# A change to a kernel

A Trainium2 kernel in Tile. Each change is traced through the code before it is run; then its result is given, and at the end why.

## The reference

~~~python
import numpy as np
import jax
import jax.numpy as jnp
def _softmax(x, axis=-1):
    return jax.nn.softmax(x, axis=axis)
def _gelu(x):
    return jax.nn.gelu(x, approximate=True)
def _silu(x):
    return jax.nn.silu(x)
def _sigmoid(x):
    return jax.nn.sigmoid(x)
def _layernorm(x, axis=-1, eps=1e-05):
    m = jnp.mean(x, axis=axis, keepdims=True)
    v = jnp.var(x, axis=axis, keepdims=True)
    return (x - m) / jnp.sqrt(v + eps)
def _scatter_add(tgt, idx, src, axis=0):
    return tgt.at[idx].add(src)
def _segment_sum(src, seg, n):
    return jax.ops.segment_sum(src, seg, n)
kernel_name = 'mk_seq_postln_d1_jaxref_r8_7f11da'
def setup_inputs(seed: int=0):
    np.random.seed(seed)
    _w = jnp.asarray
    def _L0_attn_setup():
        import jax, jax.numpy as jnp
        import numpy as np
        B, S, E, H = (2, 256, 256, 16)
        D = E // H
        NEG = -1e+30
        def alibi_slopes(n_heads):
            return jnp.asarray(2.0 ** (-8.0 * np.arange(1, n_heads + 1) / n_heads), dtype=jnp.float32)
        key = jax.random.key(seed)
        ks = jax.random.split(key, 5)
        sc = 0.02
        return {'x': jax.random.normal(ks[0], (B, S, E), dtype=jnp.float32), 'Wq': jax.random.normal(ks[1], (E, E), dtype=jnp.float32) * sc, 'Wk': jax.random.normal(ks[2], (E, E), dtype=jnp.float32) * sc, 'Wv': jax.random.normal(ks[3], (E, E), dtype=jnp.float32) * sc, 'Wo': jax.random.normal(ks[4], (E, E), dtype=jnp.float32) * sc, 'bo': jnp.zeros((E,), dtype=jnp.float32)}
    _L0_attn_in = _L0_attn_setup()
    def _L0_ffn_setup():
        import jax, jax.numpy as jnp
        import numpy as np
        H = 256
        E = 64
        I = 64
        SI = 64
        TOP_K = 8
        B, T = (2, 64)
        key = jax.random.key(seed)
        ks = jax.random.split(key, 8)
        s = 0.02
        return {'h': jax.random.normal(ks[0], (B, T, H), jnp.float32), 'gate_w': jax.random.normal(ks[1], (E, H), jnp.float32) * s, 'gu_w': jax.random.normal(ks[2], (E, 2 * I, H), jnp.float32) * s, 'dp_w': jax.random.normal(ks[3], (E, H, I), jnp.float32) * s, 'sh_gate_w': jax.random.normal(ks[4], (SI, H), jnp.float32) * s, 'sh_up_w': jax.random.normal(ks[5], (SI, H), jnp.float32) * s, 'sh_down_w': jax.random.normal(ks[6], (H, SI), jnp.float32) * s, 'sh_gate1_w': jax.random.normal(ks[7], (1, H), jnp.float32) * s}
    _L0_ffn_in = _L0_ffn_setup()
    _d = {'L0_attn_x': _L0_attn_in['x'], 'L0_attn_Wq': _L0_attn_in['Wq'], 'L0_attn_Wk': _L0_attn_in['Wk'], 'L0_attn_Wv': _L0_attn_in['Wv'], 'L0_attn_Wo': _L0_attn_in['Wo'], 'L0_attn_bo': _L0_attn_in['bo'], 'L0_ffn_gate_w': _L0_ffn_in['gate_w'], 'L0_ffn_gu_w': _L0_ffn_in['gu_w'], 'L0_ffn_dp_w': _L0_ffn_in['dp_w'], 'L0_ffn_sh_gate_w': _L0_ffn_in['sh_gate_w'], 'L0_ffn_sh_up_w': _L0_ffn_in['sh_up_w'], 'L0_ffn_sh_down_w': _L0_ffn_in['sh_down_w'], 'L0_ffn_sh_gate1_w': _L0_ffn_in['sh_gate1_w']}
    _x0 = _d['L0_attn_x']
    _d['L0_attn_x'] = jax.random.normal(jax.random.fold_in(jax.random.key(seed), 1), (4, 512, 256), dtype=_x0.dtype)
    del _x0
    return _d
def reference(L0_attn_x, L0_attn_Wq, L0_attn_Wk, L0_attn_Wv, L0_attn_Wo, L0_attn_bo, L0_ffn_gate_w, L0_ffn_gu_w, L0_ffn_dp_w, L0_ffn_sh_gate_w, L0_ffn_sh_up_w, L0_ffn_sh_down_w, L0_ffn_sh_gate1_w):
    def _L0_attn_ref(x, Wq, Wk, Wv, Wo, bo):
        import jax, jax.numpy as jnp
        import numpy as np
        B, S, E, H = (2, 256, 256, 16)
        D = E // H
        NEG = -1e+30
        def alibi_slopes(n_heads):
            return jnp.asarray(2.0 ** (-8.0 * np.arange(1, n_heads + 1) / n_heads), dtype=jnp.float32)
        b, s, e = x.shape
        q = (x @ Wq).reshape(b, s, H, D).transpose(0, 2, 1, 3)
        k = (x @ Wk).reshape(b, s, H, D).transpose(0, 2, 1, 3)
        v = (x @ Wv).reshape(b, s, H, D).transpose(0, 2, 1, 3)
        scores = jnp.einsum('bhqd,bhkd->bhqk', q, k)
        i = jnp.arange(s)[:, None]
        j = jnp.arange(s)[None, :]
        causal = j <= i
        scores = jnp.where(causal[None, None], scores, NEG)
        bias = alibi_slopes(H)[:, None, None] * (j - i).astype(jnp.float32)
        scores = scores + bias[None]
        scores = scores / jnp.sqrt(jnp.float32(D))
        w = jax.nn.softmax(scores, axis=-1)
        ctx = jnp.einsum('bhqk,bhkd->bqhd', w, v).reshape(b, s, e)
        return ctx @ Wo + bo
    def _L0_ffn_ref(h, gate_w, gu_w, dp_w, sh_gate_w, sh_up_w, sh_down_w, sh_gate1_w):
        import jax, jax.numpy as jnp
        import numpy as np
        H = 256
        E = 64
        I = 64
        SI = 64
        TOP_K = 8
        B, T = (2, 64)
        Bb, Tt, Hh = h.shape
        x = h.reshape(Bb * Tt, Hh)
        N = x.shape[0]
        logits = x @ gate_w.T
        topv, topi = jax.lax.top_k(logits, TOP_K)
        rw = jax.nn.softmax(topv.astype(jnp.float32), axis=-1).astype(x.dtype)
        W = jnp.zeros((N, E), x.dtype).at[jnp.arange(N)[:, None], topi].set(rw)
        gu = jnp.einsum('nh,eih->nei', x, gu_w)
        gate, up = (gu[..., :I], gu[..., I:])
        inter = jax.nn.silu(gate) * up
        inter_w = inter * W[:, :, None]
        out = jnp.einsum('nei,ehi->nh', inter_w, dp_w)
        sh_inter = jax.nn.silu(x @ sh_gate_w.T) * (x @ sh_up_w.T)
        sh_out = sh_inter @ sh_down_w.T
        sh_g = jax.nn.sigmoid(x @ sh_gate1_w.T)
        out = out + sh_g * sh_out
        return out.reshape(Bb, Tt, Hh)
    x = L0_attn_x
    x = _layernorm(x + _L0_attn_ref(x, L0_attn_Wq, L0_attn_Wk, L0_attn_Wv, L0_attn_Wo, L0_attn_bo), axis=-1)
    x = _layernorm(x + _L0_ffn_ref(x, L0_ffn_gate_w, L0_ffn_gu_w, L0_ffn_dp_w, L0_ffn_sh_gate_w, L0_ffn_sh_up_w, L0_ffn_sh_down_w, L0_ffn_sh_gate1_w), axis=-1)
    return x
~~~

## The kernel

This version passes the check below. Parts that the changes do not touch are left out, as marked.

~~~python
from contextlib import ExitStack
import concourse.bass as bass
import concourse.tile as tile
from concourse import mybir
from concourse.masks import make_identity
from concourse._compat import with_exitstack
FP = mybir.dt.float32
I32 = mybir.dt.int32
BF = mybir.dt.bfloat16
AF = mybir.ActivationFunctionType
ALU = mybir.AluOpType
AX = mybir.AxisListType
P = 128
HEADS, HD = 16, 16
TOP = 8
NEG = -1.0e30
BIG = 3.0e38
EPS = 1.0e-5
LIMIT = 1.0e30
AFTER = mybir.DependencyInfo(mybir.DependencyClass.Sync, mybir.DependencyReason.DATA)
SLOTS = 112
QUAD = 4
MOVE = 4
LAG = 2
def slope(h):
    return 2.0 ** (-8.0 * (h + 1) / HEADS)
# ... lines 27 to 31 left out
):
    nc = tc.nc
    B, S, E = x.shape
    NT = S // P
    KC = E // P
    NE = gate.shape[2] - 1
    NP = NE // 2
    GUC = 4
    DPC = 8
    const = ctx.enter_context(tc.tile_pool(name="g_const", bufs=1))
    wpool = ctx.enter_context(tc.tile_pool(name="g_wpool", bufs=1))
    xpool = ctx.enter_context(tc.tile_pool(name="g_xpool", bufs=3))
    apool = ctx.enter_context(tc.tile_pool(name="g_apool", bufs=1))
    tpool = ctx.enter_context(tc.tile_pool(name="g_tpool", bufs=2))
    ppool = ctx.enter_context(tc.tile_pool(name="g_ppool", bufs=2))
    small = ctx.enter_context(tc.tile_pool(name="g_small", bufs=4))
    mpool = ctx.enter_context(tc.tile_pool(name="g_mpool", bufs=3))
    dram = ctx.enter_context(tc.tile_pool(name="g_dram", bufs=2, space=bass.MemoryType.DRAM))
    ps_s = ctx.enter_context(tc.tile_pool(name="g_ps_s", bufs=2, space=bass.MemoryType.PSUM))
    ps_a = ctx.enter_context(tc.tile_pool(name="g_ps_a", bufs=2, space=bass.MemoryType.PSUM))
    ps_m = ctx.enter_context(tc.tile_pool(name="g_ps_m", bufs=1, space=bass.MemoryType.PSUM))
    xs = {}
    def load_x(b):
        xs[b] = xpool.tile([P, NT, E], FP, tag="x", name=f"x_{b}")
        nc.sync.dma_start(out=xs[b], in_=x[b].rearrange("(t p) e -> p t e", p=P))
    load_x(0)
    w_sb = {}
    for name, src in (("q", wq), ("k", wk), ("v", wv), ("o", wo)):
        w_sb[name] = wpool.tile([P, KC, E], FP, tag=f"w{name}", name=f"w{name}_sb")
        nc.sync.dma_start(out=w_sb[name], in_=src.rearrange("(c p) n -> p c n", p=P))
    qs = const.tile([P, 4], FP, name="qs")
    nc.sync.dma_start(out=qs, in_=qscale)
    bo_b = const.tile([P, E], FP, name="bo_b")
    nc.sync.dma_start(out=bo_b, in_=bo.to_broadcast([P, E]))
    gate_sb = wpool.tile([P, KC, NE + 1], FP, name="gate_sb")
    nc.sync.dma_start(out=gate_sb, in_=gate)
    gu_sb, dp_sb = [], []
    for c in range(NP // GUC):
        g_t = wpool.tile([P, GUC, KC, 2, P], FP, tag=f"gu{c}", name=f"gu_sb{c}")
        nc.sync.dma_start(out=g_t, in_=gu[:, c * GUC : (c + 1) * GUC])
        gu_sb.append(g_t)
        if c % (DPC // GUC) == 0:
            d = c * GUC // DPC
            d_t = wpool.tile([P, DPC, E], FP, tag=f"dp{d}", name=f"dp_sb{d}")
            nc.sync.dma_start(out=d_t, in_=dp[:, d * DPC : (d + 1) * DPC])
            dp_sb.append(d_t)
    shgu_sb = wpool.tile([P, KC, 2, 64], FP, name="shgu_sb")
    nc.sync.dma_start(out=shgu_sb, in_=shgu)
    shdp_sb = wpool.tile([64, E], FP, name="shdp_sb")
    nc.sync.dma_start(out=shdp_sb, in_=shdp)
    ident = const.tile([P, P], FP, name="ident")
    make_identity(nc, ident)
    dist = const.tile([P, S], FP, name="dist")
# ... lines 85 to 92 left out
    mhalf = const.tile([P, NT], FP, name="mhalf")
    nc.gpsimd.memset(mhalf, -0.5)
    def transpose_in(src, b, what):
        dst = tpool.tile([P, KC, S], FP, tag=what, name=f"{what}_{b}", bufs=2 if what == "x1T" else 1)
        for c in range(KC):
            pt = ps_a.tile([P, S], FP, tag="a", name=f"pt_{what}_{b}_{c}")
            for t in range(NT):
                nc.tensor.transpose(pt[:, t * P : (t + 1) * P], src[:, t, c * P : (c + 1) * P], ident)
            nc.scalar.copy(dst[:, c, :], pt)
        return dst
    def layernorm(r, b, n):
        st = small.tile([P, NT, 6], FP, tag="st", name=f"st{n}_{b}")
        mv = small.tile([P, NT, 2], FP, tag="mv", name=f"mv{n}_{b}")
# ... lines 106 to 108 left out
        ve = small.tile([P, NT], FP, tag="ve", name=f"ve{n}_{b}")
        nc.vector.tensor_scalar(ve, mv[:, :, 1], EPS, None, ALU.add)
        rstd = small.tile([P, NT], FP, tag="rstd", name=f"rstd{n}_{b}")
# ... lines 112 to 117 left out
    def attention(b):
# ... lines 119 to 123 left out
        qT = apool.tile([P, KC, 2, S], FP, tag="qT", name=f"qT_{b}")
        kT = apool.tile([P, KC, S], FP, tag="kT", name=f"kT_{b}")
        for c in range(KC):
            pq = ps_a.tile([P, S], FP, tag="a", name=f"pq_{b}_{c}")
# ... lines 128 to 136 left out
            pk = ps_a.tile([P, S], FP, tag="a", name=f"pk_{b}_{c}")
# ... lines 138 to 144 left out
        va = apool.tile([P, NT, HEADS, HD + 1], FP, tag="va", name=f"va_{b}")
        nc.gpsimd.memset(va[:, :, :, HD : HD + 1], 1.0)
        for t2 in range(0, NT, 2):
            pv = ps_a.tile([P, 2, E], FP, tag="a", name=f"pv_{b}_{t2}")
# ... lines 149 to 160 left out
        cx = apool.tile([P, NT, E], FP, tag="cx", name=f"cx_{b}")
        def scores(c, par, rr, t):
            w = (t + 1) * P
            pr = ppool.tile([P, 2, S], FP, tag="pr", name=f"pr_{b}_{c}_{par}_{rr}_{t}", bufs=3)
            nm = small.tile([P, 2], FP, tag="nm", name=f"nm_{b}_{c}_{par}_{rr}_{t}")
            sc = []
            for j in range(2):
                r0 = 32 * (rr + j)
                s_ps = ps_s.tile([P, S], FP, tag="s", name=f"s_{b}_{c}_{par}_{rr}_{t}_{j}")
# ... lines 170 to 185 left out
        def context(c, par, rr, t, pr):
            w = (t + 1) * P
            prT = ppool.tile([P, 2, S], FP, tag="prT", name=f"prT_{b}_{c}_{par}_{rr}_{t}")
            for j in range(2):
                pt = ps_a.tile([P, S], FP, tag="a", name=f"pt_{b}_{c}_{par}_{rr}_{t}_{j}")
                for kb in range(t + 1):
                    nc.tensor.transpose(
                        pt[:, kb * P : (kb + 1) * P], pr[:, j, kb * P : (kb + 1) * P], ident
                    )
                nc.scalar.copy(prT[:, j, :w], pt[:, :w])
            av = ps_a.tile([P, 2, HD + 1], FP, tag="a", name=f"av_{b}_{c}_{par}_{rr}_{t}")
            for j in range(2):
                h = 8 * c + 2 * (rr + j) + par
                for kb in range(t + 1):
                    nc.tensor.matmul(
                        av[:, j, :], prT[:, j, kb * P : (kb + 1) * P], va[:, kb, h, :],
                        start=(kb == 0), stop=(kb == t),
                    )
            rs = small.tile([P, 2, 1], FP, tag="rs", name=f"rs_{b}_{c}_{par}_{rr}_{t}")
            nc.vector.reciprocal(rs, av[:, :, HD : HD + 1])
            heads = cx[:, t, :].rearrange("p (c r q d) -> p c q r d", c=KC, r=4, q=2, d=HD)
            nc.vector.tensor_tensor(
                heads[:, c, par, rr : rr + 2, :], av[:, :, 0:HD], rs.to_broadcast([P, 2, HD]), ALU.mult
            )
        before = None
# ... lines 211 to 222 left out
        for t2 in range(0, NT, 2):
            po = ps_a.tile([P, 2, E], FP, tag="a", name=f"po_{b}_{t2}")
# ... lines 225 to 234 left out
        pl = ps_a.tile([P, NT, NE + 1], FP, tag="a", name=f"pl_{b}")
# ... lines 236 to 241 left out
        lg = apool.tile([P, NT, NE + 1], FP, tag="lg", name=f"lg_{b}")
        nc.vector.tensor_copy(lg, pl)
        m8 = small.tile([P, NT, TOP], FP, tag="m8", name=f"m8_{b}")
        rest = apool.tile([P, NT, NE], FP, tag="rest", name=f"rest_{b}")
        nmx = small.tile([P, NT], FP, tag="nmx", name=f"nmx_{b}")
        wt = apool.tile([P, NT, NE + 1], FP, tag="wt", name=f"wt_{b}")
# ... lines 248 to 258 left out
        sm = small.tile([P, NT], FP, tag="sm", name=f"sm_{b}")
# ... lines 260 to 268 left out
        pw = ps_a.tile([P, S], FP, tag="a", name=f"pw_{b}")
        for t in range(NT):
            nc.tensor.transpose(pw[: NE + 1, t * P : (t + 1) * P], wt[:, t, :], ident)
        wT = apool.tile([NE + 1, S], FP, tag="wT", name=f"wT_{b}")
        nc.scalar.copy(wT, pw[: NE + 1, :])
        wd = dram.tile([NE + 1, S], FP, tag="wd", name=f"wd_{b}")
# ... lines 275 to 277 left out
    def moe(b):
        x1, x1T, wd = routed.pop(b)
        acc = [ps_m.tile([P, 2, E], FP, tag=f"acc{i}", name=f"acc_{b}_{i}") for i in range(NT // 2)]
        def broadcast(p):
            wb = mpool.tile([P, S], FP, tag="wb", name=f"wb_{b}_{p}", bufs=4)
            for e in range(2 if p < NP else 1):
                nc.sync.dma_start(
                    out=wb[64 * e : 64 * e + 64, :],
                    in_=wd[2 * p + e : 2 * p + e + 1, :].to_broadcast([64, S]),
                )
            return wb
        def up(p, wb):
            m = P if p < NP else 64
            gp = ps_m.tile([P, S], FP, tag="g", name=f"g_{b}_{p}")
            uq = ps_m.tile([P, S], FP, tag="u", name=f"u_{b}_{p}")
            for which, dst in ((0, gp), (1, uq)):
                for kc in range(KC):
                    w = gu_sb[p // GUC][:, p % GUC, kc, which, :] if p < NP else shgu_sb[:, kc, which, :]
                    nc.tensor.matmul(dst[:m, :], w, x1T[:, kc, :], start=(kc == 0), stop=(kc == KC - 1))
            a = mpool.tile([P, S], FP, tag="ma", name=f"ma_{b}_{p}")
            v = mpool.tile([P, S], FP, tag="mv", name=f"mvu_{b}_{p}", bufs=2)
            nc.scalar.activation(a[:m, :], gp[:m, :], AF.Tanh, scale=0.5)
            nc.vector.scalar_tensor_tensor(a[:m, :], a[:m, :], 1.0, gp[:m, :], ALU.add, ALU.mult)
            nc.vector.tensor_tensor(v[:m, :], uq[:m, :], wb[:m, :], ALU.mult)
            nc.vector.tensor_tensor(a[:m, :], a[:m, :], v[:m, :], ALU.mult)
            return a
        def down(p, a):
            m = P if p < NP else 64
            w = dp_sb[p // DPC][:, p % DPC, :] if p < NP else shdp_sb
            for t in range(NT):
                nc.tensor.matmul(
                    acc[t // 2][:, t % 2, :], a[:m, t * P : (t + 1) * P], w,
                    start=(p == 0 and t % 2 == 0), stop=(p == NP), skip_group_check=True,
                )
# ... lines 312 to 326 left out
    for _ in attention(0):
# ... lines 328 to 331 left out
        for p, _ in enumerate(moe(b)):
            while n < (p + 1) * 40 // 31 and next(beside, beside) is not beside:
                n += 1
        for _ in beside:
# ... lines 336 to 353 left out
):
    nc = tc.nc
    fast = ctx.enter_context(ExitStack())
    B, S, E = x.shape
    NT = S // P
    KC = E // P
    NE = gate.shape[2] - 1
    NP = NE // 2
    GUC = 4
    NQ = NE // QUAD
    ROWS = SLOTS * NE
    const = fast.enter_context(tc.tile_pool(name="const", bufs=1))
    wpool = fast.enter_context(tc.tile_pool(name="wpool", bufs=1))
    xpool = fast.enter_context(tc.tile_pool(name="xpool", bufs=1))
    apool = fast.enter_context(tc.tile_pool(name="apool", bufs=1))
    tpool = fast.enter_context(tc.tile_pool(name="tpool", bufs=1))
    ppool = fast.enter_context(tc.tile_pool(name="ppool", bufs=1))
    small = fast.enter_context(tc.tile_pool(name="small", bufs=3))
    mpool = fast.enter_context(tc.tile_pool(name="mpool", bufs=2))
    dram = fast.enter_context(tc.tile_pool(name="dram", bufs=1, space=bass.MemoryType.DRAM))
    ps_a = fast.enter_context(tc.tile_pool(name="ps_a", bufs=2, space=bass.MemoryType.PSUM))
    ps_m = fast.enter_context(tc.tile_pool(name="ps_m", bufs=1, space=bass.MemoryType.PSUM))
    xs = {}
    def load_x(b):
        xs[b] = xpool.tile([P, NT, E], FP, tag=f"x{b}", name=f"x_{b}")
        nc.sync.dma_start(out=xs[b], in_=x[b].rearrange("(t p) e -> p t e", p=P))
    load_x(0)
    w_sb = {}
    def load_w(name, src):
        w_sb[name] = wpool.tile([P, KC, E], FP, tag=f"w{name}", name=f"w{name}_sb")
        nc.sync.dma_start(out=w_sb[name], in_=src.rearrange("(c p) n -> p c n", p=P))
    load_w("q", wq)
    load_w("k", wk)
    qs = const.tile([P, 4], FP, name="qs")
    nc.sync.dma_start(out=qs, in_=qscale)
    load_w("v", wv)
    bo_b = const.tile([P, E], FP, name="bo_b")
# ... lines 391 to 393 left out
    gate_sb = wpool.tile([P, KC, NE + 1], FP, name="gate_sb")
    nc.sync.dma_start(out=gate_sb, in_=gate)
    shgu_sb = wpool.tile([P, KC, 2, 64], FP, name="shgu_sb")
    nc.sync.dma_start(out=shgu_sb, in_=shgu)
    shdp_sb = wpool.tile([64, E], FP, name="shdp_sb")
    nc.sync.dma_start(out=shdp_sb, in_=shdp)
    rows_in = [dram.tile([ROWS, E], FP, name=f"rows_in{i}") for i in range(3)]
    rows_out = [dram.tile([ROWS, E], FP, name=f"rows_out{i}") for i in range(B)]
    zero = mpool.tile([SLOTS, QUAD, E], FP, tag="xq", name="zero", bufs=3)
    nc.vector.memset(zero, 0.0)
    def clear(i):
        for q in range(NQ):
            nc.sync.dma_start(
                out=rows_in[i].rearrange("(s e) h -> s e h", e=NE)[:, q * QUAD : (q + 1) * QUAD, :], in_=zero
            )
# ... lines 409 to 411 left out
    for c in range(NP // GUC):
        g_t = wpool.tile([P, GUC, KC, 2, P], FP, tag=f"gu{c}", name=f"gu_sb{c}")
# ... lines 414 to 418 left out
    ident = const.tile([P, P], FP, name="ident")
    make_identity(nc, ident)
    own = const.tile([P, 2], FP, name="own")
    nc.vector.tensor_scalar(own, qs[:, 0:2], 0.0, None, ALU.not_equal)
    pos = const.tile([P, NT], FP, name="pos")
# ... lines 424 to 427 left out
    decay = const.tile([P, NT, HEADS], FP, name="decay")
# ... lines 429 to 431 left out
    least = const.tile([P, NT, HEADS], FP, name="least")
    nc.vector.tensor_scalar(least, decay, 1.0, None, ALU.max)
    keep = const.tile([P, P], FP, name="keep")
# ... lines 435 to 438 left out
    fine = const.tile([P, NT, 4, 1], FP, name="fine")
    nc.gpsimd.memset(fine, 1.0)
    fits = const.tile([P, NT], FP, name="fits")
    nc.gpsimd.memset(fits, 1.0)
    ones = const.tile([P, P], BF, name="ones")
    nc.gpsimd.memset(ones, 1.0)
    before = const.tile([P, P], BF, name="before")
# ... lines 446 to 448 left out
    number = const.tile([P, NE], FP, name="number")
# ... lines 450 to 452 left out
    va = const.tile([P, NT, HEADS, 2 * HD], FP, name="va")
    nc.gpsimd.memset(va, 0.0)
    nc.vector.tensor_copy(va[:, :, :, HD], decay)
    def transpose_in(src, b, what, pool, tag):
        dst = pool.tile([P, KC, S], FP, tag=tag, name=f"{what}_{b}")
        pt = ps_a.tile([P, KC, S], FP, tag="a", name=f"pt_{what}_{b}")
        for c in range(KC):
            for t in range(NT):
                nc.tensor.transpose(pt[:, c, t * P : (t + 1) * P], src[:, t, c * P : (c + 1) * P], ident)
        nc.scalar.copy(dst[:, 0, :], pt[:, 0, :])
        nc.vector.tensor_copy(dst[:, 1, :], pt[:, 1, :])
        return dst
    def layernorm(r, name):
        n = r.shape[1]
        st = small.tile([P, n, 6], FP, tag=f"st{n}", name=f"st_{name}")
        mv = small.tile([P, n, 2], FP, tag=f"mv{n}", name=f"mv_{name}")
# ... lines 469 to 472 left out
        ve = small.tile([P, n], FP, tag=f"ve{n}", name=f"ve_{name}")
        nc.vector.tensor_scalar(ve, mv[:, :, 1], EPS, None, ALU.add)
        rstd = small.tile([P, n], FP, tag=f"rstd{n}", name=f"rstd_{name}")
        step = small.tile([P, n], FP, tag=f"step{n}", name=f"step_{name}")
        nc.vector.tensor_scalar(rstd.bitcast(I32), ve.bitcast(I32), 1, None, ALU.arith_shift_right)
        nc.vector.tensor_scalar(
            rstd.bitcast(I32), rstd.bitcast(I32), -1.0, float(0x5F3759DF), ALU.mult, ALU.add
        )
        for _ in range(3):
# ... lines 482 to 488 left out
    def attention(b, alone):
# ... lines 490 to 492 left out
        qT = apool.tile([P, KC, 2, S], FP, tag="qT", name=f"qT_{b}")
        kT = apool.tile([P, KC, S], FP, tag="kT", name=f"kT_{b}")
        for c in range(KC):
            ps = ps_a.tile([P, 2, S], FP, tag="a", name=f"pqk_{b}_{c}")
            for i, n in enumerate("qk"):
                for kc in range(KC):
                    nc.tensor.matmul(
                        ps[:, i, :], w_sb[n][:, kc, c * P : (c + 1) * P], xT[:, kc, :],
                        start=(kc == 0), stop=(kc == KC - 1),
                    )
            for par in range(2):
                nc.vector.tensor_scalar(qT[:, c, par, :], ps[:, 0, :], own[:, par : par + 1], None, ALU.mult)
            nc.scalar.copy(kT[:, c, :], ps[:, 1, :])
            yield
        pv = ps_a.tile([P, NT, HEADS, HD], FP, tag="a", name=f"pv_{b}")
# ... lines 508 to 513 left out
        for t in range(NT):
            nc.vector.tensor_tensor(
                va[:, t, :, 0:HD], pv[:, t], decay[:, t, :, None].to_broadcast([P, HEADS, HD]), ALU.mult
            )
        nc.gpsimd.tensor_tensor(xb, xb, bo_b[:, None, :].to_broadcast([P, NT, E]), ALU.add)
        yield
        cx = tpool.tile([P, NT, E], FP, tag="xT", name=f"cx_{b}")
        probs = {}
        def exps(c, par, kb):
            w = S - kb * P
            pr = ppool.tile([P, 4, w], FP, tag=f"pr{kb}", name=f"pr_{b}_{c}_{par}_{kb}")
            probs[c, par, kb] = pr
            for r2 in range(0, 4, 2):
                s_ps = ps_a.tile([P, 2, S], FP, tag="a", name=f"sT_{b}_{c}_{par}_{kb}_{r2}")
                for r in range(2):
                    rows = slice(32 * (r2 + r), 32 * (r2 + r) + 32)
                    nc.tensor.matmul(
                        s_ps[:, r, :w], kT[rows, c, kb * P : (kb + 1) * P], qT[rows, c, par, kb * P :],
                        start=True, stop=True,
                    )
                nc.scalar.activation(pr[:, r2 : r2 + 2, :], s_ps[:, :, :w], AF.Exp, scale=1.0 / HD**0.5)
            nc.vector.tensor_tensor(
                pr[:, :, 0:P], pr[:, :, 0:P], keep[:, None, :].to_broadcast([P, 4, P]), ALU.mult
            )
        def context(c, par, kb, av):
            pr = probs.pop((c, par, kb))
            for r in range(4):
                nc.tensor.matmul(
                    av[32 * r : 32 * r + 32, kb * P :], va[:, kb, 8 * c + 2 * r + par, :], pr[:, r, :],
                    start=(kb == 0), stop=(kb == NT - 1), skip_group_check=True,
                )
        def normalize(c, par, avs, pt):
            for t in range(NT):
                nc.tensor.transpose(pt[:, t * P : (t + 1) * P], avs[:, t * P : (t + 1) * P], ident)
            pt = pt.rearrange("p (t r d) -> p t r d", t=NT, r=4)
            rs = small.tile([P, NT, 4, 1], FP, tag="rs", name=f"rs_{b}_{c}_{par}")
            rel = small.tile([P, NT, 4, 1], FP, tag="rel", name=f"rel_{b}_{c}_{par}")
            nc.vector.reciprocal(rs, pt[:, :, :, HD : HD + 1])
            heads = cx.rearrange("p t (c r q d) -> p c q t r d", c=KC, r=4, q=2, d=HD)
            nc.vector.tensor_tensor(
                heads[:, c, par], pt[:, :, :, 0:HD], rs.to_broadcast([P, NT, 4, HD]), ALU.mult
            )
            bound = least.rearrange("p t (c r q) -> p c q t r", c=KC, r=4, q=2)
            nc.vector.tensor_tensor(rel[:, :, :, 0], rs[:, :, :, 0], bound[:, c, par], ALU.mult)
            nc.vector.scalar_tensor_tensor(fine, rs, 1.0 / LIMIT, fine, ALU.is_ge, ALU.mult)
            nc.vector.scalar_tensor_tensor(fine, rel, LIMIT, fine, ALU.is_le, ALU.mult)
        def sums(c, par, ps):
            avs = ppool.tile([P, S], FP, tag="avs", name=f"avs_{b}_{c}_{par}")
            nc.scalar.copy(avs, ps)
            return avs
        groups = [(c, par) for c in range(KC) for par in range(2)]
        old = None
        for new in groups + [None]:
            if alone:
                av = ps_m.tile([P, S], FP, tag="gu", name=f"av_{b}_{new}") if old else None
                for kb in range(NT):
                    if old:
                        context(*old, kb, av)
                    if new:
                        exps(*new, kb)
                    if old and kb == NT - 1:
                        avs = sums(*old, av)
                    if new or kb == NT - 1:
                        yield
                if old:
                    normalize(*old, avs, ps_m.tile([P, S], FP, tag="x", name=f"pt_c_{b}_{new}"))
            else:
                if old:
                    ps = ps_a.tile([P, 2, S], FP, tag="a", name=f"av_{b}_{new}")
                    for kb in range(NT):
                        context(*old, kb, ps[:, 0, :])
                    avs = sums(*old, ps[:, 0, :])
                    yield
                    normalize(*old, avs, ps[:, 1, :])
                    yield
                for kb in range(NT):
                    if new:
                        exps(*new, kb)
                        yield
            old = new
        cxT = transpose_in(cx, b, "cxT", apool, "kT")
        yield
        po = ps_a.tile([P, NT, E], FP, tag="a", name=f"po_{b}")
# ... lines 597 to 606 left out
    def route(b):
# ... lines 608 to 613 left out
        pl = ps_a.tile([P, NT, NE + 1], FP, tag="a", name=f"pl_{b}")
# ... lines 615 to 620 left out
        lg = apool.tile([P, NT, NE + 1], FP, tag="lg", name=f"lg_{b}")
        nc.vector.tensor_copy(lg, pl)
        yield
        m8 = small.tile([P, NT, TOP], FP, tag="m8", name=f"m8_{b}")
        rest = apool.tile([P, NT, NE], FP, tag="rest", name=f"rest_{b}")
        for t in range(NT):
            nc.vector.max(out=m8[:, t, :], in_=lg[:, t, 0:NE])
            nc.vector.match_replace(
                out=rest[:, t, :], in_to_replace=m8[:, t, :], in_values=lg[:, t, 0:NE], imm_value=-BIG
            )
        chosen = apool.tile([P, NT, NE], BF, tag="chosen", name=f"chosen_{b}")
        nc.vector.tensor_tensor(chosen, rest, lg[:, :, 0:NE], ALU.not_equal)
        yield
        slot = ps_a.tile([P, NT, NE], FP, tag="a", name=f"slot_{b}")
        nc.tensor.matmul(slot, before, chosen, start=True, stop=False, skip_group_check=True)
# ... lines 636 to 640 left out
        row = apool.tile([P, NT, NE], FP, tag="row", name=f"row_{b}")
        nc.vector.scalar_tensor_tensor(
            row, slot, float(NE), number[:, None, :].to_broadcast([P, NT, NE]), ALU.mult, ALU.add
        )
        nc.vector.tensor_tensor(row, row, chosen, ALU.mult)
        r8 = small.tile([P, NT, TOP], FP, tag="r8", name=f"r8_{b}", bufs=4)
        for t in range(NT):
            nc.vector.max(out=r8[:, t, :], in_=row[:, t, :])
        nc.vector.scalar_tensor_tensor(fits, r8[:, :, 0], ROWS + 0.5, fits, ALU.is_le, ALU.mult)
        routed[b] = [row, rest, r8]
        yield
        sig = small.tile([P, NT, 1], FP, tag="sig", name=f"sig_{b}", bufs=4)
        nc.scalar.activation(sig, lg[:, :, NE : NE + 1], AF.Tanh, scale=0.5)
        nc.vector.tensor_scalar(sig, sig, 0.25, 0.25, ALU.mult, ALU.add)
        half = ps_a.tile([64, 2, S], FP, tag="a", name=f"sh_{b}")
# ... lines 656 to 660 left out
        sa = apool.tile([64, S], FP, tag="sa", name=f"sa_{b}", bufs=3)
# ... lines 662 to 664 left out
        nmx = small.tile([P, NT], FP, tag="nmx", name=f"nmx_{b}")
        nc.vector.tensor_scalar(nmx, m8[:, :, 0], -1.0, None, ALU.mult)
        for t in range(NT):
            nc.scalar.activation(
# ... lines 669 to 673 left out
    def weights(b):
        row, rest, r8 = routed[b][0:3]
        w8 = small.tile([P, NT, TOP], FP, tag="w8", name=f"w8_{b}", bufs=4)
        weighted[b] = w8
        for t in range(NT):
            pick = apool.tile([P, TOP, NE], FP, tag="pick", name=f"pick_{b}_{t}")
# ... lines 680 to 685 left out
        sm = small.tile([P, NT, 1], FP, tag="sm", name=f"sm_{b}")
# ... lines 687 to 690 left out
    moves = [(t, k) for t in range(NT) for k in range(0, TOP, MOVE)]
    def rows_of(b, t, k, what, last):
        at = small.tile([P, MOVE], I32, tag="at", name=f"at_{what}_{b}_{t}_{k}", bufs=6)
        nc.vector.tensor_scalar(at, routed[b][2][:, t, k : k + MOVE], 1.0, last, ALU.subtract, ALU.min)
        return at
    scattered = {}
    def dispatch(b):
        scattered[b] = []
        for t, k in moves:
            at = rows_of(b, t, k, "in", 2.0 * ROWS)
            for j in range(MOVE):
                i = nc.gpsimd.indirect_dma_start(
                    out=rows_in[b % 3], out_offset=bass.IndirectOffsetOnAxis(ap=at[:, j : j + 1], axis=0),
                    in_=xs[b][:, t, :], in_offset=None, bounds_check=ROWS - 1, oob_is_err=False,
                ).ins
                tc.declare_no_dep(i, group=f"rows_{b}", reason="distinct rows")
                tc.add_to_no_dep_group(f"rows_{b}", i)
                scattered[b].append(i)
            yield
    def experts(b, alone):
        src = rows_in[b % 3].rearrange("(s e) h -> s e h", e=NE)
        dst = rows_out[b].rearrange("(s e) h -> s e h", e=NE)
        def load(q):
            xq = mpool.tile([SLOTS, QUAD, E], FP, tag="xq", name=f"xq_{b}_{q}", bufs=3)
            i = nc.sync.dma_start(out=xq, in_=src[:, q * QUAD : (q + 1) * QUAD, :]).ins
            for n in scattered[b]:
                tc.add_manual_dep(i, n.name, AFTER)
            dq = mpool.tile([P, QUAD // 2, E], FP, tag="dq", name=f"dq_{b}_{q}", bufs=3)
            nc.sync.dma_start(out=dq, in_=dp[:, 2 * q : 2 * q + 2, :])
            return xq, dq
        def transposes(q, j, xq):
            if alone and j:
                ps = ps_a.tile([P, 2, S], FP, tag="a", name=f"px_{b}_{q}_{j}")[:, 0, 0 : 4 * SLOTS]
            else:
                ps = ps_m.tile([P, 4 * SLOTS], FP, tag="x", name=f"px_{b}_{q}_{j}")
            ps = ps.rearrange("p (e c s) -> p e c s", e=2, c=KC)
            for e in range(2):
                for c in range(KC):
                    nc.tensor.transpose(
                        ps[:, e, c, :], xq[:, 2 * j + e, c * P : (c + 1) * P], ident[:SLOTS, :SLOTS]
                    )
            xt = mpool.tile([P, 2, KC, SLOTS], FP, tag=f"xt{j}", name=f"xt_{b}_{q}_{j}")
            if j == 0:
                nc.scalar.copy(xt, ps)
            else:
                nc.vector.tensor_copy(xt, ps)
            return xt
        def up(q, j, xt, gu_ps):
            p = 2 * q + j
            for which in range(2):
                for kc in range(KC):
                    for e in range(2):
                        nc.tensor.matmul(
                            gu_ps[64 * e : 64 * e + 64, j, which, :],
                            gu_sb[p // GUC][:, p % GUC, kc, which, 64 * e : 64 * e + 64], xt[:, e, kc, :],
                            start=(kc == 0), stop=(kc == KC - 1), skip_group_check=True,
                        )
        def gated(q, gu_ps):
            a = mpool.tile([P, 2, SLOTS], FP, tag="ma", name=f"ma_{b}_{q}")
            nc.scalar.activation(a, gu_ps[:, :, 0, :], AF.Tanh, scale=0.5)
            nc.vector.scalar_tensor_tensor(a, a, 1.0, gu_ps[:, :, 0, :], ALU.add, ALU.mult)
            nc.vector.tensor_tensor(a, gu_ps[:, :, 1, :], a, ALU.mult)
            return a
        def down(q, a, dq):
            ys = ps_m.tile([SLOTS, 2, 2, E], FP, tag="y", name=f"y_{b}_{q}")
            for j in range(2):
                for e in range(2):
                    nc.tensor.matmul(
                        ys[:, e, j, :], a[64 * e : 64 * e + 64, j, :], dq[64 * e : 64 * e + 64, j, :],
                        start=True, stop=True,
                    )
            yq = mpool.tile([SLOTS, 2, 2, E], FP, tag="yq", name=f"yq_{b}_{q}")
            nc.scalar.copy(yq.rearrange("s j e h -> s e j h"), ys)
            nc.sync.dma_start(
                out=dst[:, q * QUAD : (q + 1) * QUAD, :], in_=yq.rearrange("s j e h -> s (j e) h")
            )
        def shared():
            sa, sig = routed[b][3:5]
            sd = ps_a.tile([P, NT, E], FP, tag="a", name=f"sd_{b}")
            for t in range(NT):
                nc.tensor.matmul(sd[:, t, :], sa[:, t * P : (t + 1) * P], shdp_sb, start=True, stop=True)
            for t in range(NT):
                nc.vector.scalar_tensor_tensor(
                    xs[b][:, t, :], sd[:, t, :], sig[:, t, :], xs[b][:, t, :], ALU.mult, ALU.add
                )
        data = {0: load(0)}
        data[1] = load(1)
        yield
        xts = [transposes(0, j, data[0][0]) for j in range(2)]
        late = None
        for q in range(NQ):
            if q + 2 < NQ:
                data[q + 2] = load(q + 2)
            if alone and q % 2:
                gu_ps = ps_a.tile([P, 2, S], FP, tag="a", name=f"gu_{b}_{q}")[:, 0, 0 : 4 * SLOTS]
            else:
                gu_ps = ps_m.tile([P, 4 * SLOTS], FP, tag="gu", name=f"gu_{b}_{q}")
            gu_ps = gu_ps.rearrange("p (j w s) -> p j w s", j=2, w=2)
            nxt = []
            for j in range(2):
                up(q, j, xts[j], gu_ps)
                if j == 1:
                    a = gated(q, gu_ps)
                if q + 1 < NQ:
                    nxt.append(transposes(q + 1, j, data[q + 1][0]))
                if j == 1:
                    if late is not None:
                        down(*late)
                    late = (q, a, data.pop(q)[1])
                yield
            xts = nxt
            if q == 2:
                shared()
                yield
        down(*late)
        yield
    def combine(b):
        acc, w8 = xs[b], weighted.pop(b)
        got = {}
        for n in range(len(moves) + LAG):
            if n < len(moves):
                t, k = moves[n]
                at = rows_of(b, t, k, "out", ROWS - 1.0)
                g = mpool.tile([P, MOVE, E], FP, tag="got", name=f"got_{b}_{t}_{k}", bufs=LAG + 1)
                for j in range(MOVE):
                    nc.gpsimd.indirect_dma_start(
                        out=g[:, j, :], out_offset=None, in_=rows_out[b],
                        in_offset=bass.IndirectOffsetOnAxis(ap=at[:, j : j + 1], axis=0),
                        bounds_check=ROWS - 1, oob_is_err=False,
                    )
                got[n] = g
            if n >= LAG:
                t, k = moves[n - LAG]
                g = got.pop(n - LAG)
                for j in range(MOVE):
                    nc.vector.scalar_tensor_tensor(
                        acc[:, t, :], g[:, j, :], w8[:, t, k + j : k + j + 1], acc[:, t, :], ALU.mult, ALU.add
                    )
                if t % 2 and k + MOVE == TOP:
                    yield
                    part = slice(t - 1, t + 1)
                    layernorm(acc[:, part, :], f"2_{b}_{t}")
                    nc.sync.dma_start(
                        out=out[b].rearrange("(t p) e -> p t e", p=P)[:, part, :], in_=acc[:, part, :]
                    )
            yield
    def out_of_range():
        row = const.tile([P, 1], FP, name="row")
        nc.vector.tensor_reduce(row, fine, AX.XYZ, ALU.min)
        nc.vector.tensor_reduce(fits[:, 0:1], fits, AX.X, ALU.min)
        good = const.tile([P, 1], BF, name="good")
        nc.vector.tensor_tensor(good, row, fits[:, 0:1], ALU.mult)
        count = ps_a.tile([P, 2, S], FP, tag="a", name="count")[:, 0, :]
        nc.tensor.matmul(count[0:1, 0:1], good, ones[:, 0:1], start=True, stop=True)
        flag = const.tile([1, 1], mybir.dt.int32, name="flag")
        nc.vector.tensor_scalar(flag, count[0:1, 0:1], P - 0.5, None, ALU.is_lt)
        return nc.values_load(flag, min_val=0, max_val=1)
    def weave(*parts):
        total = max(round(n / (hi - lo)) for n, lo, hi, _ in parts)
        done = [0] * len(parts)
        for i in range(total):
            for m, (n, lo, hi, g) in enumerate(parts):
                while done[m] < n and (done[m] + 0.5) / n * (hi - lo) + lo < (i + 1) / total:
                    done[m] += 1
                    next(g, None)
    def rest_of(*parts):
        for g in parts:
            for _ in g:
                pass
    A, J, R, W, D, F, C = 21, 29, 7, 5, 8, 34, 12
    attn = [attention(b, b < B - 1) for b in range(B)]
    find, weigh, send, work, back = (
        [f(b) for b in range(B)]
        for f in (route, weights, dispatch, lambda b: experts(b, b > 0), combine)
    )
    with tc.manual_schedule():
        weave((A + 1, 0, 1, attn[0]))
        rest_of(attn[0])
        weave((A + 1, 0, 1, attn[1]), (R, 0, 0.5, find[0]), (4, 0.55, 1, send[0]), (W, 0.55, 1, weigh[0]))
        rest_of(attn[1], find[0], weigh[0])
        weave(
            (A + 1, 0, 1, attn[2]), (R, 0, 0.5, find[1]), (4, 0, 0.4, send[0]),
            (4, 0.55, 1, send[1]), (W, 0.55, 1, weigh[1]), (1, 0.95, 1, work[0]),
        )
        rest_of(attn[2], find[1], send[0], weigh[1])
        weave(
            (F, 0, 1, work[0]), (J, 0, 0.75, attn[3]), (R, 0, 0.25, find[2]), (4, 0, 0.2, send[1]),
            (D, 0.3, 0.7, send[2]), (W, 0.3, 0.7, weigh[2]), (R, 0.77, 1, find[3]),
            (1, 0.95, 1, work[1]),
        )
        rest_of(work[0], attn[3], send[1], send[2], weigh[2], find[3])
        again = out_of_range()
        weave(
            (F, 0, 1, work[1]), (D, 0, 0.55, send[3]), (W, 0, 0.5, weigh[3]), (5, 0.58, 1, back[0]),
            (1, 0.95, 1, work[2]),
        )
        rest_of(work[1], send[3], weigh[3])
        weave((F, 0, 1, work[2]), (7, 0, 0.4, back[0]), (8, 0.4, 1, back[1]), (1, 0.95, 1, work[3]))
        rest_of(work[2], back[0])
        weave((F, 0, 1, work[3]), (4, 0, 0.2, back[1]), (C, 0.25, 1, back[2]))
        rest_of(work[3], back[1], back[2], back[3])
    fast.close()
    with tc.If(again > 0):
        general_path(
            tc, x, wq, wk, wv, wo, bo, qscale, gate, gu, dp, shgu, shdp, out
        )
def kernel(**inputs):
# ... lines 898 to 902 left out
    def layout(a):
        return _np.ascontiguousarray(a)
    x = _np.asarray(inputs["L0_attn_x"])
    b, s, e = x.shape
# ... lines 907 to 910 left out
    ne, i2, _ = gu_w.shape
# ... lines 912 to 918 left out
    arrays = {
# ... lines 920 to 926 left out
        "gate": layout(gate.reshape(ne + 1, kc, P).transpose(2, 1, 0)),
        "gu": layout(
            gu_w.reshape(ne // 2, 2, 2, i, kc, P).transpose(5, 0, 4, 2, 1, 3).reshape(P, ne // 2, kc, 2, 2 * i)
        ),
# ... lines 931 to 935 left out
    args = [
        nc.dram_tensor(f"in_{n}_dram", a.shape, _mybir.dt.from_np(a.dtype), kind="ExternalInput").ap()
        for n, a in arrays.items()
    ]
    args.append(nc.dram_tensor("out_0_dram", x.shape, _mybir.dt.float32, kind="ExternalOutput").ap())
    with _tile.TileContext(nc) as tc:
        kernel_body(tc, *args)
    r = _run(nc, [{f"in_{n}_dram": a for n, a in arrays.items()}], core_ids=[0])
    return r.results[0]["out_0_dram"]
~~~

## The check

Each version is built for the chip and then run in the instruction-level simulator with its race detector on. The run must end, and the outputs must be finite and agree with the reference within bounds. A version can fail by a data race, a semaphore race, a deadlock, NaN or inf, wrong values, a read of memory that it has not written, or a refusal by the build. The simulator fills memory that was never written with NaN and refuses most reads of bytes that still belong to an earlier tile. Tile gives a tile its slot at its first write; tiles of one tag take their slots in the order in which the code first writes them, while other ready work may be reordered; a deadlock over slots is found when the kernel is built. The race detector takes semaphore waits and drains, with what follows from them, as order. Queue order serves between TensorE's matmuls and transposes, except in the row-tile case below; on another engine it does not order a compute instruction's write after an earlier compute instruction's read, whatever the distance. It also counts as data races, when nothing orders them, two engines on one PSUM bank and 32-partition quadrant, reads included; two matmuls from different row tiles of one tiling mode into one bank and quadrant; and two Pool instructions in which different Q7 cores both read or both write the same 16 partitions, the cores being counted from each operand's start partition. A wait on an engine's compute instruction covers its earlier compute instructions. Most reads of SBUF or PSUM bytes last written under another tensor's name are refused, padding included.

## Change 1, to the kernel above

~~~diff
--- before.py
+++ after.py
@@ -562,35 +562,47 @@
             nc.scalar.copy(avs, ps)
             return avs
         groups = [(c, par) for c in range(KC) for par in range(2)]
-        old = None
-        for new in groups + [None]:
-            if alone:
-                av = ps_m.tile([P, S], FP, tag="gu", name=f"av_{b}_{new}") if old else None
+        old = ready = None
+        for m, new in enumerate(groups + [None]):
+            if m < alone or m == alone == len(groups):
+                av = ps_m.tile([P, S], FP, tag="gu", name=f"av_{b}_{m}") if old else None
                 for kb in range(NT):
                     if old:
                         context(*old, kb, av)
                     if new:
                         exps(*new, kb)
-                    if old and kb == NT - 1:
-                        avs = sums(*old, av)
-                    if new or kb == NT - 1:
+                    if kb == 0 and ready:
+                        normalize(*ready, ps_m.tile([P, S], FP, tag="x", name=f"pt_c_{b}_{m}"))
+                        ready = None
+                    if new:
                         yield
                 if old:
-                    normalize(*old, avs, ps_m.tile([P, S], FP, tag="x", name=f"pt_c_{b}_{new}"))
+                    ready = (*old, sums(*old, av))
+                if not new:
+                    yield
             else:
                 if old:
-                    ps = ps_a.tile([P, 2, S], FP, tag="a", name=f"av_{b}_{new}")
+                    av = ps_a.tile([P, 2, S], FP, tag="a", name=f"av_{b}_{m}")[:, 0, :]
                     for kb in range(NT):
-                        context(*old, kb, ps[:, 0, :])
-                    avs = sums(*old, ps[:, 0, :])
+                        context(*old, kb, av)
+                    if ready:
+                        normalize(*ready, ps_a.tile([P, 2, S], FP, tag="a", name=f"pt_c_{b}_{m}")[:, 1, :])
+                    ready = (*old, sums(*old, av))
                     yield
-                    normalize(*old, avs, ps[:, 1, :])
+                if new:
+                    exps(*new, 0)
                     yield
-                for kb in range(NT):
+                if ready and new:
+                    normalize(*ready, ps_a.tile([P, 2, S], FP, tag="a", name=f"pt_d_{b}_{m}")[:, 0, :])
+                    ready = None
+                    yield
+                for kb in range(1, NT):
                     if new:
                         exps(*new, kb)
                         yield
             old = new
+        normalize(*ready, ps_a.tile([P, 2, S], FP, tag="a", name=f"pt_c_{b}")[:, 0, :])
+        yield
         cxT = transpose_in(cx, b, "cxT", apool, "kT")
         yield
         po = ps_a.tile([P, NT, E], FP, tag="a", name=f"po_{b}")
@@ -707,19 +719,24 @@
                 tc.add_to_no_dep_group(f"rows_{b}", i)
                 scattered[b].append(i)
             yield
-    def experts(b, alone):
-        src = rows_in[b % 3].rearrange("(s e) h -> s e h", e=NE)
-        dst = rows_out[b].rearrange("(s e) h -> s e h", e=NE)
-        def load(q):
+    def experts(alone):
+        steps = [(b, q) for b in range(B) for q in range(NQ)]
+        def load(n):
+            b, q = steps[n]
             xq = mpool.tile([SLOTS, QUAD, E], FP, tag="xq", name=f"xq_{b}_{q}", bufs=3)
+            src = rows_in[b % 3].rearrange("(s e) h -> s e h", e=NE)
             i = nc.sync.dma_start(out=xq, in_=src[:, q * QUAD : (q + 1) * QUAD, :]).ins
-            for n in scattered[b]:
-                tc.add_manual_dep(i, n.name, AFTER)
+            for m in scattered[b]:
+                tc.add_manual_dep(i, m.name, AFTER)
+            return xq
+        def load_down(n):
+            b, q = steps[n]
             dq = mpool.tile([P, QUAD // 2, E], FP, tag="dq", name=f"dq_{b}_{q}", bufs=3)
             nc.sync.dma_start(out=dq, in_=dp[:, 2 * q : 2 * q + 2, :])
-            return xq, dq
-        def transposes(q, j, xq):
-            if alone and j:
+            return dq
+        def transposes(n, j, xq):
+            b, q = steps[n]
+            if b >= alone and j:
                 ps = ps_a.tile([P, 2, S], FP, tag="a", name=f"px_{b}_{q}_{j}")[:, 0, 0 : 4 * SLOTS]
             else:
                 ps = ps_m.tile([P, 4 * SLOTS], FP, tag="x", name=f"px_{b}_{q}_{j}")
@@ -735,8 +752,8 @@
             else:
                 nc.vector.tensor_copy(xt, ps)
             return xt
-        def up(q, j, xt, gu_ps):
-            p = 2 * q + j
+        def up(n, j, xt, gu_ps):
+            p = 2 * steps[n][1] + j
             for which in range(2):
                 for kc in range(KC):
                     for e in range(2):
@@ -745,13 +762,14 @@
                             gu_sb[p // GUC][:, p % GUC, kc, which, 64 * e : 64 * e + 64], xt[:, e, kc, :],
                             start=(kc == 0), stop=(kc == KC - 1), skip_group_check=True,
                         )
-        def gated(q, gu_ps):
-            a = mpool.tile([P, 2, SLOTS], FP, tag="ma", name=f"ma_{b}_{q}")
+        def gated(n, gu_ps):
+            a = mpool.tile([P, 2, SLOTS], FP, tag="ma", name="ma_{}_{}".format(*steps[n]))
             nc.scalar.activation(a, gu_ps[:, :, 0, :], AF.Tanh, scale=0.5)
             nc.vector.scalar_tensor_tensor(a, a, 1.0, gu_ps[:, :, 0, :], ALU.add, ALU.mult)
             nc.vector.tensor_tensor(a, gu_ps[:, :, 1, :], a, ALU.mult)
             return a
-        def down(q, a, dq):
+        def down(n, a, dq):
+            b, q = steps[n]
             ys = ps_m.tile([SLOTS, 2, 2, E], FP, tag="y", name=f"y_{b}_{q}")
             for j in range(2):
                 for e in range(2):
@@ -761,10 +779,11 @@
                     )
             yq = mpool.tile([SLOTS, 2, 2, E], FP, tag="yq", name=f"yq_{b}_{q}")
             nc.scalar.copy(yq.rearrange("s j e h -> s e j h"), ys)
-            nc.sync.dma_start(
+            dst = rows_out[b].rearrange("(s e) h -> s e h", e=NE)
+            nc.scalar.dma_start(
                 out=dst[:, q * QUAD : (q + 1) * QUAD, :], in_=yq.rearrange("s j e h -> s (j e) h")
             )
-        def shared():
+        def shared(b):
             sa, sig = routed[b][3:5]
             sd = ps_a.tile([P, NT, E], FP, tag="a", name=f"sd_{b}")
             for t in range(NT):
@@ -773,34 +792,37 @@
                 nc.vector.scalar_tensor_tensor(
                     xs[b][:, t, :], sd[:, t, :], sig[:, t, :], xs[b][:, t, :], ALU.mult, ALU.add
                 )
-        data = {0: load(0)}
-        data[1] = load(1)
-        yield
-        xts = [transposes(0, j, data[0][0]) for j in range(2)]
+        rows = {n: load(n) for n in range(3)}
+        wd = {n: load_down(n) for n in range(2)}
+        yield
+        xts = [transposes(0, j, rows[0]) for j in range(2)]
         late = None
-        for q in range(NQ):
-            if q + 2 < NQ:
-                data[q + 2] = load(q + 2)
-            if alone and q % 2:
+        for n, (b, q) in enumerate(steps):
+            if n + 3 < len(steps):
+                rows[n + 3] = load(n + 3)
+            if b >= alone and q % 2:
                 gu_ps = ps_a.tile([P, 2, S], FP, tag="a", name=f"gu_{b}_{q}")[:, 0, 0 : 4 * SLOTS]
             else:
                 gu_ps = ps_m.tile([P, 4 * SLOTS], FP, tag="gu", name=f"gu_{b}_{q}")
             gu_ps = gu_ps.rearrange("p (j w s) -> p j w s", j=2, w=2)
             nxt = []
             for j in range(2):
-                up(q, j, xts[j], gu_ps)
+                up(n, j, xts[j], gu_ps)
                 if j == 1:
-                    a = gated(q, gu_ps)
-                if q + 1 < NQ:
-                    nxt.append(transposes(q + 1, j, data[q + 1][0]))
+                    a = gated(n, gu_ps)
+                if n + 1 < len(steps):
+                    nxt.append(transposes(n + 1, j, rows[n + 1]))
                 if j == 1:
                     if late is not None:
                         down(*late)
-                    late = (q, a, data.pop(q)[1])
+                    late = (n, a, wd.pop(n))
+                    if n + 2 < len(steps):
+                        wd[n + 2] = load_down(n + 2)
                 yield
             xts = nxt
+            rows.pop(n)
             if q == 2:
-                shared()
+                shared(b)
                 yield
         down(*late)
         yield
@@ -846,49 +868,34 @@
         nc.vector.tensor_scalar(flag, count[0:1, 0:1], P - 0.5, None, ALU.is_lt)
         return nc.values_load(flag, min_val=0, max_val=1)
     def weave(*parts):
-        total = max(round(n / (hi - lo)) for n, lo, hi, _ in parts)
-        done = [0] * len(parts)
-        for i in range(total):
-            for m, (n, lo, hi, g) in enumerate(parts):
-                while done[m] < n and (done[m] + 0.5) / n * (hi - lo) + lo < (i + 1) / total:
-                    done[m] += 1
-                    next(g, None)
-    def rest_of(*parts):
-        for g in parts:
+        steps = []
+        for m, (n, lo, hi, g) in enumerate(parts):
+            steps += [(lo + (i + 0.5) / n * (hi - lo), m, g) for i in range(n)]
+        for _, _, g in sorted(steps, key=lambda s: s[:2]):
+            next(g, None)
+        for *_, g in parts:
             for _ in g:
                 pass
-    A, J, R, W, D, F, C = 21, 29, 7, 5, 8, 34, 12
-    attn = [attention(b, b < B - 1) for b in range(B)]
-    find, weigh, send, work, back = (
-        [f(b) for b in range(B)]
-        for f in (route, weights, dispatch, lambda b: experts(b, b > 0), combine)
-    )
+    attn = [attention(b, n) for b, n in enumerate((NT, NT, 2, 0))]
+    find, weigh, send, back = ([f(b) for b in range(B)] for f in (route, weights, dispatch, combine))
+    work = experts(2)
+    def check_range():
+        nonlocal again
+        again = out_of_range()
+        yield
+    again = None
+    A, R, W, D, F, C = 24, 7, 5, 8, 33, 12
     with tc.manual_schedule():
-        weave((A + 1, 0, 1, attn[0]))
-        rest_of(attn[0])
-        weave((A + 1, 0, 1, attn[1]), (R, 0, 0.5, find[0]), (4, 0.55, 1, send[0]), (W, 0.55, 1, weigh[0]))
-        rest_of(attn[1], find[0], weigh[0])
         weave(
-            (A + 1, 0, 1, attn[2]), (R, 0, 0.5, find[1]), (4, 0, 0.4, send[0]),
-            (4, 0.55, 1, send[1]), (W, 0.55, 1, weigh[1]), (1, 0.95, 1, work[0]),
+            (A, 0, 60, attn[0]),
+            (A, 60, 120, attn[1]), (R, 60, 84, find[0]), (D, 90, 135, send[0]), (W, 92, 120, weigh[0]),
+            (12, 120, 148, attn[2]), (R, 121, 145, find[1]), (D, 150, 195, send[1]), (W, 150, 190, weigh[1]),
+            (16, 148, 240, attn[2]), (R, 240, 262, find[2]), (D, 268, 313, send[2]), (W, 268, 300, weigh[2]),
+            (31, 243, 345, attn[3]), (R, 345, 367, find[3]), (D, 372, 417, send[3]), (W, 372, 400, weigh[3]),
+            (1, 370, 371, check_range()),
+            (1, 140, 142, work), (F, 150, 275, work), (F, 275, 400, work), (F, 400, 480, work), (F, 480, 560, work),
+            (C, 320, 372, back[0]), (C, 418, 478, back[1]), (C, 488, 556, back[2]), (C, 562, 620, back[3]),
         )
-        rest_of(attn[2], find[1], send[0], weigh[1])
-        weave(
-            (F, 0, 1, work[0]), (J, 0, 0.75, attn[3]), (R, 0, 0.25, find[2]), (4, 0, 0.2, send[1]),
-            (D, 0.3, 0.7, send[2]), (W, 0.3, 0.7, weigh[2]), (R, 0.77, 1, find[3]),
-            (1, 0.95, 1, work[1]),
-        )
-        rest_of(work[0], attn[3], send[1], send[2], weigh[2], find[3])
-        again = out_of_range()
-        weave(
-            (F, 0, 1, work[1]), (D, 0, 0.55, send[3]), (W, 0, 0.5, weigh[3]), (5, 0.58, 1, back[0]),
-            (1, 0.95, 1, work[2]),
-        )
-        rest_of(work[1], send[3], weigh[3])
-        weave((F, 0, 1, work[2]), (7, 0, 0.4, back[0]), (8, 0.4, 1, back[1]), (1, 0.95, 1, work[3]))
-        rest_of(work[2], back[0])
-        weave((F, 0, 1, work[3]), (4, 0, 0.2, back[1]), (C, 0.25, 1, back[2]))
-        rest_of(work[3], back[1], back[2], back[3])
     fast.close()
     with tc.If(again > 0):
         general_path(
~~~

### Trace

1. Hunks, in order.
 - `attention`: the loop takes `m < alone or m == alone == len(groups)`. `normalize` is deferred through `ready`. Tags: `gu` and `x` in `ps_m`, `a` in `ps_a`, `avs` and `pr{kb}` in `ppool`.
 - `experts(alone)`: one generator over `steps`, all (b, q). `load` runs three ahead and `load_down` two ahead. Tags `xq` (3), `dq` (3), `xt{j}`, `ma`, `y`, `yq`.
 - `down`: the store to `rows_out[b]` moves to `nc.scalar.dma_start`.
 - `shared(b)`: takes b.
 - `weave`: a sort by position, then a drain. `rest_of` is gone and all work sits in one table.

2. Do `avs` and `pr{kb}`, one slot each, survive the deferral? With alone=4, m=1 has old=g0: context and exps alternate over kb, `ready` is None, and at the end `ready = (*old, sums(*old, av))`. At m=2, `if kb == 0 and ready` runs `normalize` on g0's `avs`. Only after kb=3 does `sums` write the next `avs`. In the else path `normalize(*ready, ...)` stands before `ready = (*old, sums(*old, av))`. At m=4 with alone=4, the kb=0 pass normalizes g2, then g3 becomes ready and the line after the loop normalizes it. `context` pops each `pr` before `exps` writes that kb again. Every read precedes the overwrite in code order, and Tile supplies the wait.

3. Does `ps_a` with two slots lock up? In the else path `av` takes one slot and `pt_c` the other. `sums` reads `av` afterwards, but needs no third slot. `pt_d` is written after `exps(*new, 0)`, whose tiles are already consumed by activations. No yield lies between the first write of `av` and `sums`, so another generator cannot slip in. Closed.

4. Can `av` in tag `gu` of `ps_m` collide with the expert stream? attn[2] has alone=2, and its 12 steps end at 148. The following step sits at 148 + 0.5/16·92 = 150.9. The first expert loop step is at 150 + 0.5/33·125 = 151.9, so any `sums` left from m=1 comes first. A yield in lines 490-492 or 597-606 is left out and not guessed. For the tail of `attention` the table must supply enough steps. The old `A + 1` = 22 and J = 29 fit four yields outside the group loop and `cxT`. That gives about 23 yields for alone=4 (A=24 suffices), about 27 for alone=2 (28 steps) and about 29 for alone=0 (31 steps). This count is inferred, but it fits.

5. Are the scatters complete when `load` lists them? `dispatch` yields 4·2 = 8 times, D=8. send[0] ends at 132.2, and the first work step is at 141. `load(16)` is issued at n=13, the 28th loop step, near 254; send[1] ends before 195. `load(32)` falls near 379 against send[2] before 313. `load(48)` falls near 467 against send[3] before 417. `scattered[b]` is full each time. dispatch(3) writes `rows_in[0]` from 372, after the loads of batch 0, all issued by 275. Closed.

6. Do `xq` and `dq` rotate safely? At n=0, `load(3)` reuses the slot of row 0, whose transposes were written before the loop. At n=20, `load(23)` reuses slot 20, transposed during n=19. `load_down(n + 2)` reuses the slot of n−1 and follows `down(*late)` for n−1. At n=61 the guard `n + 2 < len(steps)` admits 63, the last. Closed.

7. Is the scalar-queue store legal? `yq` is SBUF and `dst` is DRAM, with no cast; the Trainium skill's DMA page makes a DMA issued from ACT an HWDGE one, and plain copies belong there. Tile waits for the `nc.scalar.copy` before it. Closed.

8. Is `again` assigned before use? `check_range` has its one step at 370.5, before the `tc.If`. find[3]'s last listed step is at 365.4 and attn[3] ends before 345, so `fine` and `fits` have had their updates, as far as the printed lines show.

9. How many `next` calls does `work` need before its last store? NE = 64, QUAD = 4, NQ = 16, so `steps` has 64 entries. The yields are 1 after the first loads, 2·64 = 128 in the j loop, 4 after `shared(b)`, and 1 after the final `down(*late)`: 134 in all. The old generator gave 1 + 33 + 1 = 35, which agrees with the old 1 + F = 35.

10. How many does the table give? `(1, 140, 142, work)` plus four entries with F = 33: 1 + 132 = 133. Call 133 stops at the yield of n=63, j=1. There `down(*late)` has stored n=62, and `late = (63, a, wd.pop(n))` is only recorded. The store of (b=3, q=15) needs call 134.

11. When is call 134 made? Only in the drain, `for *_, g in parts:`, after every sorted step. The sorted steps include `(C, 562, 620, back[3])`. `combine` yields 10 + 2 = 12 times and C = 12, so all its gathers and output stores are issued before the drain.

12. Do earlier batches have the same hole? For b=0, `down(15)` runs at n=16, j=1, in the second F, before back[0] at 320. For b=1 it is n=32, j=1, at 400 + 1.5/33·80 = 403.6, before 418. For b=2 it is about 483.6, before 488. Only batch 3 lacks a following step.

13. What does combine(3) read then? `in_=rows_out[b]` is a DRAM tile of its own, `rows_out3`. Its rows for experts 60 to 63 are written only by `down(63)`. The printed `clear` writes `rows_in[i]`, not `rows_out`; lines 409-411 are left out and not guessed at. Tile takes its dependencies from code order, so the later store waits for the gathers instead of the reverse. That is no race and no cycle, but it is the wrong order. With 512 tokens each choosing 8 of 64 experts, some choose 60 to 63. Their rows come back as the NaN fill, pass into `got`, and `scalar_tensor_tensor` multiplies them into `acc`, which is layernormed and stored.

14. Could the fallback hide it? `again` tests only `fine` and `fits`, which are unaffected by this, so the general path is not taken.

15. Forecast: the other changed places close on printed lines, apart from the inferred step count. The missing 134th step is certain on every schedule: the last quad of the last batch is stored after its gathers. The cause is a read of unwritten DRAM, which the simulator fills with NaN, so NaN in the combine and the output is the likeliest first sign, with a report of an unwritten read second.

Verdict before the run: it produces NaN or inf (chance of passing: 4 in 100).

### Result

The version produced NaN or inf.

~~~text
NonfiniteError: rows_out3_115 has 1024 nan elements, 3.125% of the runs that the gather moves
~~~

## Trying a fix

Steps 9 to 13 found it. The 1024 NaN elements in `rows_out3_115` are four rows of `E` = 256; one gather moves 128·256 = 32768, hence 3.125%. `work` needs a 134th call before `back[3]` starts near 564; an extra entry moves no other step.

~~~diff
--- before.py
+++ after.py
@@ -895,4 +895,5 @@
             (1, 370, 371, check_range()),
             (1, 140, 142, work), (F, 150, 275, work), (F, 275, 400, work), (F, 400, 480, work), (F, 480, 560, work),
+            (1, 560, 562, work),
             (C, 320, 372, back[0]), (C, 418, 478, back[1]), (C, 488, 556, back[2]), (C, 562, 620, back[3]),
         )
~~~

The new step sits at 561, after call 133 near 558.8 and before the first gather of `back[3]` near 564.4. It runs `down(63)`, so Tile makes those gathers wait for the last store. No tile or slot is added. The printed yields of `dispatch` and `combine` match D and C; A, R and W rest partly on left-out lines. A second fault there, or a race that the NaN stopped short of, is the remaining risk. Chance of passing: 88 in 100.

The patched version passed the check.

The run confirms the cure: the last quad is stored before `back[3]` gathers, and no second fault showed (not run on a chip). The entry adds no wait beyond this store's and keeps the single generator and the table. `D` and `C` match their printed yields; `A`, `R` and `W` rest partly on left-out lines, as the forecast says, and the pass does not prove each of them exact.

## Why change 1 failed

The deciding rule comes from the code: a step belongs where its `next` is called, and Tile takes dependencies from code order, so a store traced after the reads waits for them.

Before the change each batch had its own generator, and `rest_of(work[3], back[1], back[2], back[3])` drained the work before starting `back[3]`. A chip would be harmed too (not run): the gathers would fetch whatever `rows_out3` held, giving wrong rows.

The trace in hindsight. The trace's verdict was right, by the right cause, and steps 9 to 11 decided it. Step 12's contrast holds: 403.6 and 483.6 fall before 418 and 488. Recounted, the 28th step near 254, the 379 and 467, the `dq` slots and C = 12 also hold. Step 4 rested on left-out lines: its 23, 27 and 29 are an inference from `A + 1` and J, compatible with the pass but not proved by it. Step 8 fits the patched version's pass, which keeps `check_range()` and the `tc.If`. The failing run ended at the gather, so the end of step 13 (`got`, `acc` and the stored output) and the fallback of step 14 were not reached in it. The message settles step 15's doubt: NaN at the gather, no unwritten-read report. The forecast of the try held as well.

To carry over. When a generator that holds back a store is stepped from a table, as after merging per-batch generators, count its yields up to the call that issues the store, and check that this call comes before the first step that reads what is stored.
